# A change to a kernel

A Trainium2 kernel in Tile for eight cores. Each change is traced through the code before it is run; then its result is given, and at the end why.

## The inputs

From the reference program:

~~~python
kernel_name = 'mk_conv_attn_hybrid_d2_conv_nhwc256_r2_bd814d'
~~~

The reference program's inputs, by name, type and shape, before any split over the cores:

~~~text
x: bfloat16 [4, 32, 32, 128]
L0_conv_Wq: bfloat16 [128, 128]
L0_conv_Wk: bfloat16 [128, 128]
L0_conv_Wv: bfloat16 [128, 128]
L0_conv_w_lr: bfloat16 [128]
L0_conv_w_forget: bfloat16 [128]
L0_conv_w_eta: bfloat16 [128]
L0_conv_w1_0: bfloat16 [128, 256]
L0_conv_w2_0: bfloat16 [256, 128]
L0_conv_w1_1: bfloat16 [128, 256]
L0_conv_w2_1: bfloat16 [256, 128]
L1_attn_Wt: bfloat16 [128, 32]
L1_attn_Wx: bfloat16 [128, 32]
L1_attn_bh: bfloat16 [32]
L1_attn_Wa: bfloat16 [32, 1]
L1_attn_ba: bfloat16 [1]
L1_ffn_Wr: bfloat16 [128, 8]
L1_ffn_br: bfloat16 [8]
L1_ffn_ln_g: bfloat16 [8, 128]
L1_ffn_ln_b: bfloat16 [8, 128]
L1_ffn_W1: bfloat16 [8, 128, 512]
L1_ffn_b1: bfloat16 [8, 512]
L1_ffn_W2: bfloat16 [8, 512, 128]
L1_ffn_b2: bfloat16 [8, 128]
~~~

## The kernel

This version passes the check below. Parts that the changes do not touch are left out, as marked.

~~~python
import math
import ml_dtypes
import numpy as np
import concourse.bass as bass
from concourse import mybir
AF = mybir.ActivationFunctionType
ALU = mybir.AluOpType
AX = mybir.AxisListType
BF = mybir.dt.bfloat16
F32 = mybir.dt.float32
PSUM = bass.MemoryType.PSUM
GC1 = math.sqrt(2.0 / math.pi)
GA = 0.044715
NT = 32
NEG = -30000.0
def input_shard_spec():
    return {"x": (("core_a", "core_b"), None, None, None)}
def _consts():
    p = np.arange(128)
    g4 = (p[:, None] // 4 == p[None, :] // 4).astype(np.float32) / 4.0
    lg = np.zeros((128, 4, 128), np.float32)
    for g in range(4):
# ... lines 23 to 33 left out
    for t in range(128):
        for r in range(32):
# ... lines 36 to 38 left out
            if t + o >= 144:
                msk[1, t, r, 3] = NEG
    return cf, cb, msk.reshape(2, 128, 128)
def kernel(tc, ins, outs):
    nc = tc.nc
    pe, ve, ac, gp, sp = nc.tensor, nc.vector, nc.scalar, nc.gpsimd, nc.sync
# ... lines 45 to 52 left out
    def powr(out, in_, pre, e):
        n = in_.shape[0]
        if e not in ph_:
            ph_[e] = cst.tile([128, 8], F32, name="pw%d" % len(ph_))
            gp.memset(ph_[e][:], e)
        if pre is not None:
            ve.tensor_scalar(out, in_, pre[0], None, pre[1])
            in_ = out
        gp.tensor_tensor(out, in_, ph_[e][0:n, 0 : in_.shape[1]], ALU.pow)
    def mm(out, lhsT, rhs, start, stop, skip=False):
        return pe.matmul(out, lhsT, rhs, start=start, stop=stop, skip_group_check=skip)
    with tc.tile_pool(name="cst", bufs=1) as cst:
        eyef = cst.tile([128, 128], F32, name="eyef")
        eyeb = cst.tile([128, 128], BF, name="eyeb")
        band = cst.tile([128, 160], BF, name="band")
        g4 = cst.tile([128, 128], F32, name="g4")
        lg = cst.tile([128, 4, 128], F32, name="lg")
        ind = cst.tile([128, 8, 32], F32, name="ind")
        maskt = cst.tile([128, 32, 4], F32, name="maskt")
        xall = cst.tile([128, 8, 128], BF, name="xall")
        xv = xf.rearrange("(j p) c -> p j c", p=128)
        wkx = cst.tile([128, 131], BF, name="wkx")
        wq = cst.tile([128, 128], BF, name="wq")
        wv = cst.tile([128, 128], BF, name="wv")
        w10 = cst.tile([128, 256], BF, name="w10")
        a_w = cst.tile([128, 2, 128], BF, name="a_w")
        b_w = cst.tile([128, 256], BF, name="b_w")
        d_w = cst.tile([128, 2, 128], BF, name="d_w")
        glp = cst.tile([64, 32, 2, 32], BF, name="glp")
        sp.dma_start(out=xall[:, 0:4, :], in_=xv[:, 0:4, :])
        ac.dma_start(out=xall[:, 4:8, :], in_=xv[:, 4:8, :])
        gp.dma_start(out=eyeb[:], in_=cb_d[:, 0:128])
        sp.dma_start(out=g4[:], in_=cf_d[:, 0:128])
        ac.dma_start(out=wkx[:, 0:128], in_=ins["L0_conv_Wk"][:, :])
# ... lines 87 to 89 left out
        ac.dma_start(out=wv[:], in_=ins["L0_conv_Wv"][:, :])
# ... lines 91 to 94 left out
        sp.dma_start(out=d_w[:], in_=ins["L0_conv_w2_1"].rearrange("(c p) d -> p c d", p=128))
        gp.memset(glp[:], 0.0)
        xown = cst.tile([128, 4, 128], BF, name="xown")
        xwin = cst.tile([128, 5, 128], BF, name="xwin")
        wt4 = cst.tile([128, 32], BF, name="wt4")
        wx4 = cst.tile([128, 32], BF, name="wx4")
        bh4 = cst.tile([128, 1], BF, name="bh4")
        wabd = cst.tile([128, 4], BF, name="wabd")
        w1 = cst.tile([128, 8, 512], BF, name="w1")
        w2 = cst.tile([128, 8, 4, 128], BF, name="w2")
        wr_b = cst.tile([128, 8], BF, name="wr_b")
        br_b = cst.tile([1, 8], BF, name="br_b")
        lngb = cst.tile([8, 2, 128], BF, name="lngb")
        b1r = cst.tile([32, 128], BF, name="b1r")
        b2r = cst.tile([1, 8, 128], BF, name="b2r")
        onesr = cst.tile([1, 128], BF, name="onesr")
# ... lines 111 to 138 left out
        ktok = cst.tile([128, 8, 128], BF, name="ktok")
        kT = cst.tile([128, 1024], BF, name="kT")
        kaT = cst.tile([128, 32, 32], BF, name="kaT")
        nvT = cst.tile([128, 1024], BF, name="nvT")
        xnT = cst.tile([128, 1024], BF, name="xnT")
        gnsb = cst.tile([128, 2], F32, name="gnsb")
        coef = lambda n, w=32: cst.tile([128, w], F32, name=n)
        sT, omf, eta, bt, b2, rb, rb2, soe, ooe = (coef(n) for n in ("sT", "omf", "eta", "bt", "b2", "rb", "rb2", "soe", "ooe"))
        al, bpre = coef("al", 33), coef("bpre", 33)
        kbT = cst.tile([128, 1024], BF, name="kbT")
        kvbT = cst.tile([128, 1024], BF, name="kvbT")
        cc_ = cst.tile([128, 8, 32], F32, name="cc")
        c2 = cst.tile([128, 8, 32], F32, name="c2")
        fw = cst.tile([128, 4, 256], BF, name="fw")
        fws = cst.tile([128, 4, 256], BF, name="fws")
        w1g = cst.tile([128, 8, 512], BF, name="w1g")
        gT = cst.tile([128, 8], F32, name="gT")
        bT = cst.tile([128, 8], BF, name="bT")
        v32 = lambda t: t[:].rearrange("p (t i) -> p t i", i=32)
        bc = lambda c, a, n: c[:, a : a + n, None].to_broadcast([128, n, 32])
        with tc.tile_pool(name="su", bufs=1) as su, tc.tile_pool(name="sups", bufs=1, space=PSUM) as sups:
            st = su.tile([128, 2, 6], F32, name="st")
            pxt = []
            for h in range(2):
                p = sups.tile([128, 512], BF, name="pxt%d" % h)
# ... lines 164 to 167 left out
            mv = su.tile([128, 2], F32, name="mv")
            ve.bn_aggr(mv[:], st[:])
            m2 = su.tile([128, 1], F32, name="m2")
            ve.tensor_tensor(m2[:], mv[:, 0:1], mv[:, 0:1], ALU.mult)
            ve.tensor_tensor(mv[:, 1:2], mv[:, 1:2], m2[:], ALU.add)
            pg = sups.tile([128, 2], F32, name="pg", tag="ps", bufs=1)
            mm(pg[:], g4[:], mv[:], True, True)
            gm = su.tile([128, 2], F32, name="gm")
            ve.tensor_copy(gm[:], pg[:])
            gm2 = su.tile([128, 1], F32, name="gm2")
            ve.tensor_tensor(gm2[:], gm[:, 0:1], gm[:, 0:1], ALU.mult)
            gv = su.tile([128, 1], F32, name="gv")
# ... lines 180 to 184 left out
            th = su.tile([128, 8, 3], F32, name="th")
            ss = su.tile([128, 8], F32, name="ss")
            pw = sups.tile([128, 8, 3], F32, name="pw")
            pks = []
            for h in range(2):
                pk = sups.tile([128, 4, 128], F32, name="pk%d" % h)
# ... lines 191 to 197 left out
            sq = su.tile([128, 4, 128], F32, name="sq")
            ac.activation(sq[:], pks[0][:], AF.Square)
            ve.reduce_sum(ss[:, 0:4], sq[:], AX.X)
            sq1 = su.tile([128, 128], F32, name="sq1")
            for j in range(4):
                ac.activation(sq1[:], pks[1][:, j, :], AF.Square, accum_out=ss[:, 4 + j : 5 + j])
            ac.activation(th[:], pw[:], AF.Tanh, scale=0.5)
            rs = su.tile([128, 8], F32, name="rs")
            powr(rs[:], ss[:], (1e-24, ALU.max), -0.5)
            pco = sups.tile([128, 4, 24], F32, name="pco", tag="ps", bufs=1)
            for g in range(4):
                mm(pco[:, g, :], lg[:, g, :], th[:].rearrange("p j k -> p (j k)"), True, True)
            for h in range(2):
                ve.tensor_tensor(ktok[:, 4 * h : 4 * h + 4, :], pks[h][:], rs[:, 4 * h : 4 * h + 4, None].to_broadcast([128, 4, 128]), ALU.mult)
                pkt = sups.tile([128, 512], BF, name="pkt%d" % h, tag="pkt", bufs=1)
                for j in range(4):
                    pe.transpose(pkt[:, 128 * j : 128 * j + 128], ktok[:, 4 * h + j, :], eyeb[:])
                ac.activation(kT[:, 512 * h : 512 * h + 512], pkt[:], AF.Copy)
            pcv = pco[:].rearrange("p g (j k) -> p k j g", k=3)
            r32 = lambda t: t.rearrange("p (j g) -> p j g", g=4)
            ve.tensor_scalar(r32(eta[:]), pcv[:, 2], 0.5, 2e-5, ALU.add, ALU.max)
            ve.tensor_scalar(r32(omf[:]), pcv[:, 1], -1.0, 0.5, ALU.mult, ALU.add)
            ve.tensor_scalar(r32(sT[:]), pcv[:, 0], 0.5, -0.1 * 2.0 / 4096.0, ALU.add, ALU.mult)
            for h in range(2):
                pv = sups.tile([128, 512], F32, name="pv", tag="pv", bufs=1)
# ... lines 223 to 225 left out
            e0 = su.tile([128, 32], F32, name="e0")
            e1 = su.tile([128, 32], F32, name="e1")
            zer = su.tile([128, 32], F32, name="zer")
# ... lines 229 to 241 left out
            ret = su.tile([128, 32], F32, name="ret")
            ve.reciprocal(ret[:], eta[:])
            def scaled(eng, b):
                s8, c8 = slice(8 * b, 8 * b + 8), slice(256 * b, 256 * b + 256)
                return [
                    lambda: eng.tensor_tensor(kaT[:, s8, :], v32(kT)[:, s8, :], bc(al, 8 * b, 8), ALU.mult),
                    lambda: eng.tensor_tensor(v32(kbT)[:, s8, :], v32(kT)[:, s8, :], bc(rb, 8 * b, 8), ALU.mult),
                    lambda: eng.tensor_tensor(nvT[:, c8], nvT[:, c8], kT[:, c8], ALU.add),
                    lambda: eng.tensor_tensor(v32(kvbT)[:, s8, :], v32(nvT)[:, s8, :], bc(rb, 8 * b, 8), ALU.mult),
                ]
            for f in scaled(ve, 0)[0:2]:
                f()
            ve.tensor_tensor(b2[:], bt[:], bt[:], ALU.mult)
            ve.tensor_tensor(soe[:], sT[:], ret[:], ALU.mult)
            ve.tensor_tensor(ooe[:], omf[:], ret[:], ALU.mult)
            for f in scaled(ve, 0)[2:4]:
# ... lines 258 to 260 left out
            indb = cst.tile([128, 8, 32], F32, name="indb")
            eb = cst.tile([128, 8, 32], F32, name="eb")
            fb = cst.tile([128, 8, 32], F32, name="fb")
            mm_ = cst.tile([128, 8, 32], F32, name="mm_")
# ... lines 265 to 268 left out
            gp.tensor_tensor(indb[:], ind[:], bpre[:, None, 1:33].to_broadcast([128, 8, 32]), ALU.mult)
            ve.tensor_tensor_scan(f2(mm_), f2(eb), f2(indb), 0.0, ALU.mult, ALU.add)
            ve.tensor_tensor_scan(f2(cc_), f2(fb), f2(mm_), 0.0, ALU.mult, ALU.add)
            ve.tensor_tensor(f2(c2), f2(cc_), f2(indb), ALU.subtract)
        ET = mybir.EngineType
        with (
            tc.tile_pool(name="sc", bufs=1) as sc,
            tc.tile_pool(name="scps", bufs=1, space=PSUM) as scps,
            tc.manual_schedule(engines={ET.PE, ET.Activation, ET.DVE, ET.Pool}),
        ):
            gc = sc.tile([128, 8, 1024], BF, name="gc")
            hist = sc.tile([128, 8, 256], BF, name="hist")
            def tk(shape):
                return scps.tile(shape, F32, name="tk", tag="tk", bufs=3)
            def glp_piece(b):
                t0 = max(1, 8 * b)
                n = 8 * b + 8 - t0
                pgl = tk([64, 8, 32])
                for t in range(t0, t0 + n):
                    for c in range(2):
                        mm(pgl[32 * c : 32 * c + 32, t - t0, :], kT[:, 32 * t - 32 : 32 * t], kT[:, 32 * t : 32 * t + 32], True, True)
                def fin():
                    for c in range(2):
                        rw = slice(32 * c, 32 * c + 32)
                        ve.tensor_tensor(
                            glp[rw, t0 : t0 + n, c, :], pgl[rw, 0:n, :], bpre[rw, t0 : t0 + n, None].to_broadcast([32, n, 32]), ALU.mult
                        )
                return fin
            def gram_piece(j, a, n):
                pgc = tk([128, 8, 32])
                mm(pgc[:, 0:n, :].rearrange("p a b -> p (a b)"), kT[:, 128 * j : 128 * j + 128], kT[:, 32 * a : 32 * (a + n)], True, True)
                raw = sc.tile([128, 8, 32], F32, name="graw", tag="graw", bufs=2)
                ac.activation(raw[:, 0:n, :], pgc[:, 0:n, :], AF.Copy)
                gp.tensor_tensor(
                    gc[:, j, 32 * a : 32 * (a + n)].rearrange("p (a b) -> p a b", b=32),
                    raw[:, 0:n, :],
                    c2[:, j, a - 1 : a + n - 1, None].to_broadcast([128, n, 32]),
                    ALU.mult,
                )
            pieces = []
            for t0 in range(0, NT, 8):
                for j in range(8):
                    a = max(t0, 4 * j + 2)
                    if a < t0 + 8:
                        pieces.append((j, a, t0 + 8 - a))
            npiece = 0
            ks = sc.tile([128, 8, 128], BF, name="ks")
            ABT = sc.tile([128, 2, 256], BF, name="ABT0")
            DT = sc.tile([128, 256], BF, name="DT0")
            A, B, D = a_w[:], b_w[:], d_w[:]
            p0 = tk([128, 512])
            p1_ = tk([128, 256])
            for c in range(2):
                mm(p0[:, 128 * c : 128 * c + 128], A[:, c, :], eyeb[:], True, True)
                mm(p0[:, 256 + 128 * c : 384 + 128 * c], B[:, 128 * c : 128 * c + 128], eyeb[:], True, True)
                mm(p1_[:, 128 * c : 128 * c + 128], D[:, c, :], eyeb[:], True, True)
            ac.activation(ABT[:].rearrange("p a b -> p (a b)"), p0[:], AF.Copy)
            ac.activation(DT[:], p1_[:], AF.Copy)
            vA = scps.tile([128, 256], F32, name="vA")[:]
            vB = scps.tile([128, 256], F32, name="vB")[:]
            def newpa():
                return scps.tile([128, 64], F32, name="pa", tag="pa", bufs=1)
            def pa_prefetch(pa, t):
                nh = (t - 2) // 4 + 1 if t >= 2 else 0
                ops = []
                for c in range(2):
                    o = pa[:, 32 * c : 32 * c + 32]
                    ops.append((o, w10[:, 128 * c : 128 * c + 128], kaT[:, t, :], c == 0, t == 0 and c == 1, True))
                for j in range(nh):
                    rows = 32 * ((t - 2) % 4 + 1) if j == nh - 1 else 128
                    for c in range(2):
                        o = pa[:, 32 * c : 32 * c + 32]
                        ops.append((o, hist[0:rows, j, 128 * c : 128 * c + 128], gc[0:rows, j, 32 * t : 32 * t + 32], False, False, True))
                return [lambda a=a: mm(*a) for a in ops]
            def st_(shape, name, dt=BF, bufs=2):
                return sc.tile(shape, dt, name=name, tag=name, bufs=bufs)
            K3 = 1.0 / (3 * GA)
            KAP = 6.0 * GC1 * GA
            glp_piece(0)()
            npiece = 0
            pool_extra = [f for b in range(1, 4) for f in scaled(gp, b)]
            pa = newpa()
            for f in pa_prefetch(pa, 0):
                f()
            flat = lambda x: x if len(x.shape) == 2 else x.rearrange("p a b -> p (a b)")
            todo = lambda n: tail.pop(n)() if n in tail else None
            tail = {}
            U = {"A": flat(A), "B": B, "D": flat(D)}
            us = sc.tile([128, 256], F32, name="us", tag="us", bufs=2)
            ve.tensor_scalar(us[:], U["D"], ooe[:, 0:1], None, ALU.mult)
            vD = None
            for t in range(NT):
                tok = slice(32 * t, 32 * t + 32)
                last = t == NT - 1
                rs_ = (t + 1) % 8 == 0
                g0 = st_([128, 64], "g0")
                ac.activation(g0[:], pa[:], AF.Gelu_apprx_tanh)
                y0 = st_([128, 64], "y0", F32)
                ac.activation(y0[:], pa[:], AF.Square)
                todo("gram")
                fin = glp_piece((t + 4) // 8) if t % 8 == 4 and t < 24 else None
                p1 = scps.tile([128, 32], F32, name="ph", tag="ph", bufs=1)
                mm(p1[:], eyeb[:], kbT[:, tok], True, False)
                for c in range(2):
                    mm(p1[:], U["A"][:, 128 * c : 128 * c + 128], g0[:, 32 * c : 32 * c + 32], False, c == 1)
                h1 = st_([128, 32], "h1")
                ve.tensor_scalar(h1[:], p1[:], b2[:, t : t + 1], None, ALU.mult)
                z0 = st_([128, 64], "z0", F32)
                ve.scalar_tensor_tensor(z0[:], y0[:], 1.0 / GA, pa[:], ALU.add, ALU.mult)
                v0 = st_([128, 64], "v0", F32)
                ve.scalar_tensor_tensor(v0[:], y0[:], K3, g0[:], ALU.add, ALU.mult)
                q0 = st_([128, 64], "q0", F32)
                ve.tensor_scalar(q0[:], v0[:], -0.5 * KAP, 0.5, ALU.mult, ALU.add)
                if fin:
                    fin()
                t1 = tk([32, 256])
                for c in range(2):
                    mm(t1[:, 128 * c : 128 * c + 128], g0[:, 32 * c : 32 * c + 32], eyeb[:], True, True)
                todo("Atr")
                g0t = st_([32, 256], "g0t")
                ac.activation(g0t[:], t1[:], AF.Copy)
                t0 = st_([128, 64], "t0", F32)
                ac.activation(t0[:], z0[:], AF.Tanh, scale=GC1 * GA)
                pb = scps.tile([128, 64], F32, name="pc", tag="pc", bufs=1)
                for c in range(2):
                    mm(pb[:, 32 * c : 32 * c + 32], U["B"][:, 128 * c : 128 * c + 128], h1[:], True, True)
                g1 = st_([128, 64], "g1")
                ac.activation(g1[:], pb[:], AF.Gelu_apprx_tanh)
                y1 = st_([128, 64], "y1", F32)
                ac.activation(y1[:], pb[:], AF.Square)
                todo("Btr")
                todo("Dtr")
                todo("DTc")
                p2 = scps.tile([128, 32], F32, name="ph", tag="ph", bufs=1)
                mm(p2[:], eyeb[:], kvbT[:, tok], True, False)
                for c in range(2):
                    mm(p2[:], U["A"][:, 128 * c : 128 * c + 128], g0[:, 32 * c : 32 * c + 32], False, False)
                for c in range(2):
                    mm(p2[:], U["D"][:, 128 * c : 128 * c + 128], g1[:, 32 * c : 32 * c + 32], False, c == 1)
                v1 = st_([128, 64], "v1", F32)
                ve.scalar_tensor_tensor(v1[:], y1[:], K3, g1[:], ALU.add, ALU.mult)
                z1 = st_([128, 64], "z1", F32)
                ve.scalar_tensor_tensor(z1[:], y1[:], 1.0 / GA, pb[:], ALU.add, ALU.mult)
                t1_ = st_([128, 64], "t1_", F32)
                ac.activation(t1_[:], z1[:], AF.Tanh, scale=GC1 * GA)
                if "ABTc" in tail:
                    ABT = tail["ABTc"]()
                AT, BT = ABT[:, 0, :], ABT[:, 1, :]
                tg = tk([32, 512])
                for c in range(2):
                    mm(tg[:, 128 * c : 128 * c + 128], g1[:, 32 * c : 32 * c + 32], eyeb[:], True, True)
                mm(tg[:, 384:512], h1[:], eyeb[:], True, True)
                pre = []
                if not last:
                    npa = newpa()
                    pre = pa_prefetch(npa, t + 1)
                for f in pre[: min(6, max(2, len(pre) - 2))]:
                    f()
                dh2 = st_([128, 32], "dh2")
                ve.tensor_scalar(dh2[:], p2[:], soe[:, t : t + 1], None, ALU.mult)
                q1 = st_([128, 64], "q1", F32)
                ve.tensor_scalar(q1[:], v1[:], -0.5 * KAP, 0.5, ALU.mult, ALU.add)
                d0 = st_([128, 64], "d0")
                ve.scalar_tensor_tensor(d0[:], t0[:], -1.0, q0[:], ALU.add, ALU.mult)
                pd1 = scps.tile([128, 64], F32, name="pc", tag="pc", bufs=1)
                for c in range(2):
                    mm(pd1[:, 32 * c : 32 * c + 32], DT[:, 128 * c : 128 * c + 128], dh2[:], True, True)
                p3 = scps.tile([128, 32], F32, name="ph", tag="ph", bufs=1)
                mm(p3[:], eyeb[:], dh2[:], True, False)
                mm(tg[:, 256:384], dh2[:], eyeb[:], True, True)
                gdh = st_([32, 512], "gdh")
                ac.activation(gdh[:], tg[:], AF.Copy)
                pd = tk([64, 128])
                mm(pd[:], d0[:], eyeb[:], True, True)
                d0t = st_([64, 128], "d0t")
                ac.activation(d0t[:], pd[:], AF.Identity, bias=bt[0:64, t : t + 1], scale=bt[0:64, t : t + 1])
                late = 2 if len(pre) > 2 else 0
                for f in pre[6 : len(pre) - late]:
                    f()
                e1_ = st_([128, 64], "e1_", F32)
                ve.scalar_tensor_tensor(e1_[:], t1_[:], -1.0, q1[:], ALU.add, ALU.mult)
                da1 = st_([128, 64], "da1")
                ve.scalar_tensor_tensor(da1[:], e1_[:], 1.0, pd1[:], ALU.add, ALU.mult)
                for c in range(2):
                    mm(p3[:], BT[:, 128 * c : 128 * c + 128], da1[:, 32 * c : 32 * c + 32], False, c == 1)
                dh1 = st_([128, 32], "dh1")
                ve.tensor_copy(dh1[:], p3[:])
                th_ = tk([32, 256])
                for c in range(2):
                    mm(th_[:, 128 * c : 128 * c + 128], da1[:, 32 * c : 32 * c + 32], eyeb[:], True, True)
                hd = st_([32, 256], "hd")
                ac.activation(hd[:], th_[:], AF.Copy, scale=rb2[0:32, t : t + 1])
                pd0 = scps.tile([64, 128], F32, name="pc", tag="pc", bufs=1)
                for c in range(2):
                    mm(pd0[32 * c : 32 * c + 32, :], dh1[:], AT[:, 128 * c : 128 * c + 128], True, True)
                td = tk([32, 128])
                mm(td[:], dh1[:], eyeb[:], True, True)
                dh1t = st_([32, 128], "dh1t")
                ac.activation(dh1t[:], td[:], AF.Copy)
                da0 = st_([64, 128], "da0", BF, 4)
                ve.tensor_tensor(da0[:], pd0[:], d0t[:], ALU.mult)
                for o, i in loads[2 * t : 2 * t + 2] if t < NT - 1 else loads[2 * t :]:
                    sp.dma_start(out=o, in_=i)
                for c in range(2):
                    sp.dma_start(
                        out=hist[32 * (t % 4) : 32 * (t % 4) + 32, t // 4, 128 * c : 128 * c + 128],
                        in_=da0[32 * c : 32 * c + 32, :],
                    )
                new = {n: st_([128, 256], "w" + n) for n in "ABD"}
                def upd(v, name):
                    w = new[name]
                    ve.scalar_tensor_tensor(w[:], U[name], ooe[:, t : t + 1], v, ALU.mult, ALU.add)
                    if rs_:
                        ve.tensor_scalar(w[:], w[:], bpre[:, t + 1 : t + 2], None, ALU.mult)
                pgd = tk([128, 256])
                for c in range(2):
                    mm(pgd[:, 128 * c : 128 * c + 128], gdh[:, 128 * c : 128 * c + 128], gdh[:, 256:384], True, True)
                for f in pre[len(pre) - late :] if late else []:
                    f()
                for c in range(2):
                    mm(vA[:, 128 * c : 128 * c + 128], g0t[:, 128 * c : 128 * c + 128], dh1t[:], t == 0 and c == 0, False, True)
                upd(vA, "A")
                vds = st_([128, 256], "vds", F32)
                ac.activation(vds[:], pgd[:], AF.Copy)
                gp.tensor_tensor(new["D"][:], us[:], vds[:], ALU.add)
                if rs_:
                    gp.tensor_scalar(new["D"][:], new["D"][:], bpre[:, t + 1 : t + 2], 0.0, ALU.mult, ALU.add)
                if not last:
                    mm(npa[:], da0[:], glp[:, t + 1].rearrange("p a b -> p (a b)"), False, True, True)
                mm(vB, gdh[:, 384:512], hd[:], t == 0, False, True)
                upd(vB, "B")
                if rs_ and not last:
                    for v in (vA, vB):
                        ac.activation(v, v, AF.Copy, scale=bpre[:, t + 1 : t + 2])
                tail = {}
                if not last:
                    if vD is None:
                        nvD = vds
                    else:
                        nvD = st_([128, 256], "vD", F32)
                        gp.tensor_tensor(nvD[:], vD[:], vds[:], ALU.add)
                    if rs_:
                        sc_ = st_([128, 256], "vD", F32)
                        gp.tensor_scalar(sc_[:], nvD[:], bpre[:, t + 1 : t + 2], 0.0, ALU.mult, ALU.add)
                        nvD = sc_
                    vD = nvD
                    us = st_([128, 256], "us", F32)
                    gp.tensor_scalar(us[:], new["D"][:], ooe[:, t + 1 : t + 2], 0.0, ALU.mult, ALU.add)
                    gp.tensor_tensor(us[:], us[:], vD[:], ALU.add)
                    for f in pool_extra[0:1]:
                        f()
                    del pool_extra[0:1]
                    if t == 10:
                        gp.tensor_tensor(ks[:], ktok[:], cc_[:, :, 31:32].to_broadcast([128, 8, 128]), ALU.mult)
                    hold = {}
                    def tr(p, n, i, new=new):
                        for c in range(2):
                            mm(p[:, 256 * i + 128 * c : 256 * i + 128 * c + 128], new[n][:, 128 * c : 128 * c + 128], eyeb[:], True, True)
                    DT = st_([128, 256], "DT")
                    def Dtr(hold=hold, tr=tr):
                        hold["D"] = tk([128, 256])
                        tr(hold["D"], "D", 0)
                    def DTc(DT=DT, hold=hold, t=t, rs_=rs_):
                        if rs_:
                            ac.activation(DT[:], hold["D"][:], AF.Copy)
                        else:
                            ac.activation(DT[:], hold["D"][:], AF.Copy, scale=b2[:, t + 1 : t + 2])
                    def Atr(tr=tr, hold=hold):
                        hold["p"] = tk([128, 512])
                        tr(hold["p"], "A", 0)
                    def Btr(tr=tr, hold=hold):
                        tr(hold["p"], "B", 1)
                    ABn = st_([128, 2, 256], "ABT")
                    def ABTc(ABn=ABn, hold=hold):
                        ac.activation(ABn[:].rearrange("p a b -> p (a b)"), hold["p"][:], AF.Copy)
                        return ABn
                    tail = {"DTc": DTc, "Dtr": Dtr, "Atr": Atr, "Btr": Btr, "ABTc": ABTc}
                    if npiece < len(pieces):
                        tail["gram"] = lambda a=pieces[npiece]: gram_piece(*a)
                        npiece += 1
                    pa = npa
                U = new
            pf = tk([128, 256])
            for j in range(8):
                mm(pf[:], ks[:, j, :], hist[:, j, :], j == 0, j == 7)
            ve.tensor_copy(fw[:, 1, :], U["A"][:])
            gp.tensor_copy(fw[:, 3, :], U["D"][:])
            ac.activation(fw[:, 2, :], U["B"][:], AF.Copy)
            ve.scalar_tensor_tensor(fw[:, 0, :], w10[:], al[:, 32:33], pf[:], ALU.mult, ALU.add)
        rest(tc, nc, locals())
def rest(tc, nc, L):
    pe, ve, ac, gp, sp = nc.tensor, nc.vector, nc.scalar, nc.gpsimd, nc.sync
    powr = L["powr"]
    mm, ins, outs, cst = L["mm"], L["ins"], L["outs"], L["cst"]
    eyeb, eyef, fw, fws, gnsb = L["eyeb"], L["eyef"], L["fw"], L["fws"], L["gnsb"]
    xown, xwin, wq = L["xown"], L["xwin"], L["wq"]
    NW = 544
    with tc.tile_pool(name="r", bufs=1) as r, tc.tile_pool(name="rps", bufs=1, space=PSUM) as rps:
        big = lambda shape=(128, 512), dt=F32: rps.tile(list(shape), dt, name="big", tag="big", bufs=4)
        acc_ = lambda shape=(128, 512), dt=F32: rps.tile(list(shape), dt, name="acc_", tag="acc_", bufs=4)
        f3 = lambda t: t.rearrange("p a b -> p (a b)")
        mine = r.tile([128, 512], BF, name="mine")
        every = r.tile([128, 8, 512], BF, name="every")
# ... lines 572 to 577 left out
        xwT = r.tile([128, NW], BF, name="xwT")
        ac.activation(xwT[:], pxw[:, 0:NW], AF.Identity, bias=gnsb[:, 1:2], scale=gnsb[:, 0:1])
        qtok = r.tile([128, 5, 128], BF, name="qtok")
        qs = r.tile([128, 5], F32, name="qs")
        qr = r.tile([128, 5], F32, name="qr")
# ... lines 583 to 588 left out
        sq = r.tile([128, 4, 128], F32, name="sq2")
        sq4 = r.tile([32, 128], F32, name="sq4")
        ac.activation(sq[:], pq[:], AF.Square)
        ac.activation(sq4[:], pq4[:], AF.Square, accum_out=qs[0:32, 4:5])
        ve.reduce_sum(qs[:, 0:4], sq[:], AX.X)
        powr(qr[:], qs[:], (1e-24, ALU.max), -0.5)
        lngb, b1r, w1, w1g, gT, bT = L["lngb"], L["b1r"], L["w1"], L["w1g"], L["gT"], L["bT"]
        pgb = big([128, 2, 8], BF)
# ... lines 597 to 602 left out
        b1s = r.tile([128, 32], F32, name="b1s")
# ... lines 604 to 610 left out
        qT = r.tile([128, NW], BF, name="qT")
# ... lines 612 to 618 left out
        b1f = r.tile([128, 32], F32, name="b1f")
        ve.tensor_tensor(b1f[:], pbb[:], b1s[:], ALU.add)
        wrf = r.tile([128, 8], F32, name="wrf")
# ... lines 622 to 624 left out
        brs = r.tile([128, 8], F32, name="brs")
        ve.tensor_copy(brs[:], pbr[:])
        qp = r.tile([128, 192], BF, name="qp")
        gp.memset(qp[:], 0.0)
        mv = r.tile([128, 5, 2], F32, name="mv2")
        ve.memset(mv[:], 1.0)
        qeye = r.tile([128, 128], BF, name="qeye")
        ve.tensor_scalar(qeye[:], eyeb[:], 0.25, None, ALU.mult)
        with tc.collective(replica_groups=[list(range(8))], shared_outs=[every[:]], sems=1) as col:
            (recv,) = col.sems
            col.remote_dma_broadcast_einops(every[:], mine[:], remote_sem=recv, repeat="R p f -> S p R f")
            col.wait_inc(recv, 16, acquire=[every[:]])
        def mean(i, eng):
            pm = big([128, 256])
            for b in range(4):
                mm(pm[:], qeye[:], every[:, 2 * b + i // 2, 256 * (i % 2) : 256 * (i % 2) + 256], b == 0, b == 3)
            if eng is ac:
                ac.activation(fws[:, i, :], pm[:], AF.Copy)
            else:
                ve.tensor_copy(fws[:, i, :], pm[:])
            return fws[:, i, :]
        splits = [(0, 272), (272, 544)]
        def mlp_up(W, src, name):
            g = r.tile([128, 2, NW], BF, name=name)
            for a, b in splits:
                for c in range(2):
                    p = big([128, 272])
                    mm(p[:], W[:, 128 * c : 128 * c + 128], src[:, a:b], True, True)
                    ac.activation(g[:, c, a:b], p[:], AF.Gelu_apprx_tanh)
            return g
        W10 = mean(0, ac)
        A = mean(1, ve)
        g0 = mlp_up(W10, qT, "mg0")
        B = mean(2, ve)
        h1 = r.tile([128, NW], BF, name="mh1")
        for a, b in splits:
            p = big([128, 272])
            mm(p[:], eyeb[:], qT[:, a:b], True, False)
            for c in range(2):
                mm(p[:], A[:, 128 * c : 128 * c + 128], g0[:, c, a:b], False, c == 1)
            ve.tensor_copy(h1[:, a:b], p[:])
        D = mean(3, ve)
        g1 = mlp_up(B, h1, "mg1")
        dum = r.tile([1, 2], F32, name="dum")
        ac.activation(dum[0:1, 0:1], g1[0:1, 1, NW - 1 : NW], AF.Exp)
        pX = acc_([128, 4, 128])
        pX4 = acc_([32, 128])
        pO = [acc_([128, 2, 128]) for _ in range(2)]
        def tok_sum(dst, a, n, lhs_x, x_in, first, close):
            mm(dst, lhs_x, x_in, first, False, True)
            mm(dst, h1[:, a : a + n], eyeb[:], False, False, True)
            for c in range(2):
                mm(dst, g1[:, c, a : a + n], D[:, 128 * c : 128 * c + 128], False, close and c == 1, True)
        for w in range(5):
            n = wn[w]
            dst = pX[:, w, :] if w < 4 else pX4[:]
            tok_sum(dst, 128 * w, n, eyeb[0:n, 0:n], xwin[0:n, w, :], w in (0, 4), True)
        for g in range(4):
            tok_sum(pO[g // 2][:, g % 2, :], 16 + 128 * g, 128, eyeb[:], xown[:, g, :], g % 2 == 0, False)
        xlw = r.tile([128, 5, 128], BF, name="xlw")
        st = r.tile([128, 5, 6], F32, name="st2")
        rsd = r.tile([128, 5], F32, name="rsd")
        nmr = r.tile([128, 5], F32, name="nmr")
# ... lines 688 to 704 left out
        xlT = r.tile([128, NW], BF, name="xlT")
# ... lines 706 to 712 left out
        kk = r.tile([128, 160], BF, name="kk")
        ve.tensor_scalar(qp[:, 31:159], pqa[:], L["bh4"][:, 0:1], None, ALU.add)
        ac.activation(kk[:], pka[:], AF.Copy)
        R = 192
        H = r.tile([128, 32, R], BF, name="H")
        T = r.tile([128, 32, 128], BF, name="T")
        pe_ = big([128, 32, 4])
        def sub_ap(t, off, dims):
            a = t[:]
            return bass.AP(a.tensor, a.offset + off, [list(a.ap[0])] + dims)
        def hadd(eng, r0, n):
            dst = sub_ap(H, r0 * (R + 1), [[R + 1, n], [32, 5], [1, 32]])
            i0 = sub_ap(qp, r0, [[1, n], [32, 5], [1, 32]])
            i1 = sub_ap(kk, r0, [[1, n], [32, 5], [0, 32]])
            eng.tensor_tensor(dst, i0, i1, ALU.add)
# ... lines 728 to 732 left out
        em = r.tile([128, 32, 4], F32, name="em")
        ve.tensor_tensor(f3(em[:]), f3(pe_[:]), f3(L["maskt"][:]), ALU.add)
        mx = r.tile([128, 4], F32, name="mx")
        ve.reduce_max(mx[:], em[:].rearrange("p r g -> p g r"), AX.X)
        ve.tensor_tensor(em[:], em[:], mx[:, None, :].to_broadcast([128, 32, 4]), ALU.subtract)
        exs = r.tile([128, 32, 4], F32, name="exs")
        ac.activation(f3(exs[:]), f3(em[:]), AF.Exp)
        ac.activation(dum[0:1, 1:2], exs[0:1, 0, 0:1], AF.Gelu)
        sm = r.tile([128, 4], F32, name="sm")
        ve.reduce_sum(sm[:], exs[:].rearrange("p r g -> p g r"), AX.X)
        rsm = r.tile([128, 4], F32, name="rsm")
        ve.reciprocal(rsm[:], sm[:])
        aw = r.tile([128, 4, 32], BF, name="aw")
        ve.tensor_tensor(aw[:], exs[:].rearrange("p r g -> p g r"), rsm[:, :, None].to_broadcast([128, 4, 32]), ALU.mult)
        st3 = r.tile([128, 4, 6], F32, name="st3")
        mv3 = r.tile([128, 4, 2], F32, name="mv3")
        bandv = L["band"][:].rearrange("p (a b) -> p a b", b=32)
        for h in range(2):
            ad = r.tile([128, 2, 5, 32], BF, name="ad", tag="ad", bufs=2)
# ... lines 752 to 762 left out
            at = r.tile([128, 2, 2, 128], BF, name="at", tag="at", bufs=2)
            ac.activation(at[:, 0], pat[:, 0], AF.Copy)
            ve.tensor_copy(at[0:32, 1], pat[0:32, 1])
            for g in range(2):
                mm(pO[h][:, g, :], at[:, 0, g, :], xlw[:, 2 * h + g, :], False, False, True)
                mm(pO[h][:, g, :], at[0:32, 1, g, :], xlw[0:32, 2 * h + g + 1, :], False, True, True)
            for g in range(2):
                ve.bn_stats(st3[:, 2 * h + g, :], pO[h][:, g, :])
                ve.bn_aggr(mv3[:, 2 * h + g, :], st3[:, 2 * h + g, :])
        var = f3(mv3[:, :, 1:2])
        r12 = r.tile([128, 4], F32, name="r12")
        r1 = r.tile([128, 4], F32, name="r1")
        t12 = r.tile([128, 4], F32, name="t12")
        ir2 = r.tile([128, 4], F32, name="ir2")
# ... lines 777 to 780 left out
        xn = r.tile([128, 4, 128], F32, name="xn")
        x3 = r.tile([128, 4, 128], F32, name="x3")
        xnTb = r.tile([128, 512], BF, name="xnTb")
        xnTf = r.tile([128, 512], F32, name="xnTf")
        for h in range(2):
            pxn = big([128, 256])
            for g in range(2):
                G = 2 * h + g
# ... lines 789 to 797 left out
        omine = [r.tile([128, 2, 128], BF, name="omine%d" % i) for i in range(2)]
        we = r.tile([128, 4, 8], F32, name="we")
        def up(e):
            hs = []
            for c in range(4):
                p = big([128, 512])
                mm(p[:], w1g[:, e, 128 * c : 128 * c + 128], xnTb[:], True, True)
                h = r.tile([128, 512], BF, name="h", tag="h", bufs=8)
                ac.activation(h[:], p[:], AF.Gelu, bias=b1f[:, 4 * e + c : 4 * e + c + 1])
                hs.append(h)
            return hs
        def router():
            plg = acc_([128, 4, 8])
            for g in range(4):
                mm(plg[:, g, :], xnTf[:, 128 * g : 128 * g + 128], wrf[:], True, True)
            lo = r.tile([128, 4, 8], F32, name="lo")
            ve.tensor_tensor(lo[:], plg[:], ir2[:, :, None].to_broadcast([128, 4, 8]), ALU.mult)
            ve.tensor_tensor(lo[:], lo[:], brs[:, None, :].to_broadcast([128, 4, 8]), ALU.add)
            m8 = r.tile([128, 4, 8], F32, name="m8")
            for g in range(4):
                ve.max(m8[:, g, :], lo[:, g, :])
            mid = r.tile([128, 4], F32, name="mid")
            ve.tensor_tensor(mid[:], f3(m8[:, :, 0:1]), f3(m8[:, :, 1:2]), ALU.add)
            u = r.tile([128, 4, 8], F32, name="u")
            ve.scalar_tensor_tensor(u[:], mid[:, :, None].to_broadcast([128, 4, 8]), -0.5, lo[:], ALU.mult, ALU.add)
            ac.activation(f3(u[:]), f3(u[:]), AF.Tanh)
            sel = r.tile([128, 4, 8], F32, name="sel")
# ... lines 825 to 827 left out
        for e in range(8):
# ... lines 829 to 831 left out
            po = acc_([128, 4, 128])
            mm(po[:], L["onesr"][:], L["b2r"][0:1, e, None, :].to_broadcast([1, 4, 128]), True, False, True)
            for g in range(4):
                for c in range(4):
                    mm(po[:, g, :], hs[c][:, 128 * g : 128 * g + 128], w2[:, e, c, :], False, c == 3, True)
            nacc = r.tile([128, 4, 128], F32, name="acc", tag="acc", bufs=2)
            for g in range(4):
# ... lines 839 to 841 left out
        allo = [r.tile([128, 8, 256], BF, name="allo%d" % i) for i in range(2)]
# ... lines 843 to 852 left out
~~~

## The check

Each version is built for the chip and then run in the instruction-level simulator with its race detector on. The run must end, and the outputs must be finite and agree with the reference within bounds. A version can fail by a data race, a semaphore race, a deadlock, NaN or inf, wrong values, a read of memory that it has not written, or a refusal by the build. The simulator fills memory that was never written with NaN and refuses most reads of bytes that still belong to an earlier tile. Tile gives a tile its slot at its first write; tiles of one tag take their slots in the order in which the code first writes them, while other ready work may be reordered; a deadlock over slots is found when the kernel is built.

## Change 1, to the kernel above

~~~diff
--- before.py
+++ after.py
@@ -327,7 +327,7 @@
             vA = scps.tile([128, 256], F32, name="vA")[:]
             vB = scps.tile([128, 256], F32, name="vB")[:]
             def newpa():
-                return scps.tile([128, 64], F32, name="pa", tag="pa", bufs=1)
+                return scps.tile([128, 512], F32, name="pa", tag="pa", bufs=1)[:]
             def pa_prefetch(pa, t):
                 nh = (t - 2) // 4 + 1 if t >= 2 else 0
                 ops = []
@@ -340,6 +340,11 @@
                         o = pa[:, 32 * c : 32 * c + 32]
                         ops.append((o, hist[0:rows, j, 128 * c : 128 * c + 128], gc[0:rows, j, 32 * t : 32 * t + 32], False, False, True))
                 return [lambda a=a: mm(*a) for a in ops]
+            def fill(tile, n):
+                while n > 0:
+                    w = min(n, 384)
+                    mm(tile[:, 128 : 128 + w], eyeb[:], ktok[:, 0:3, :].rearrange("p a b -> p (a b)")[:, 0:w], False, False, True)
+                    n -= w
             def st_(shape, name, dt=BF, bufs=2):
                 return sc.tile(shape, dt, name=name, tag=name, bufs=bufs)
             K3 = 1.0 / (3 * GA)
@@ -362,19 +367,21 @@
                 last = t == NT - 1
                 rs_ = (t + 1) % 8 == 0
                 g0 = st_([128, 64], "g0")
-                ac.activation(g0[:], pa[:], AF.Gelu_apprx_tanh)
+                ac.activation(g0[:], pa[:, 0:64], AF.Gelu_apprx_tanh)
                 y0 = st_([128, 64], "y0", F32)
-                ac.activation(y0[:], pa[:], AF.Square)
+                ac.activation(y0[:], pa[:, 0:64], AF.Square)
                 todo("gram")
                 fin = glp_piece((t + 4) // 8) if t % 8 == 4 and t < 24 else None
-                p1 = scps.tile([128, 32], F32, name="ph", tag="ph", bufs=1)
-                mm(p1[:], eyeb[:], kbT[:, tok], True, False)
-                for c in range(2):
-                    mm(p1[:], U["A"][:, 128 * c : 128 * c + 128], g0[:, 32 * c : 32 * c + 32], False, c == 1)
+                p1_ = scps.tile([128, 512], F32, name="ph", tag="ph", bufs=1)
+                p1 = p1_[:, 0:32]
+                mm(p1, eyeb[:], kbT[:, tok], True, False)
+                fill(p1_, 320)
+                for c in range(2):
+                    mm(p1, U["A"][:, 128 * c : 128 * c + 128], g0[:, 32 * c : 32 * c + 32], False, c == 1)
                 h1 = st_([128, 32], "h1")
-                ve.tensor_scalar(h1[:], p1[:], b2[:, t : t + 1], None, ALU.mult)
+                ve.tensor_scalar(h1[:], p1, b2[:, t : t + 1], None, ALU.mult)
                 z0 = st_([128, 64], "z0", F32)
-                ve.scalar_tensor_tensor(z0[:], y0[:], 1.0 / GA, pa[:], ALU.add, ALU.mult)
+                ve.scalar_tensor_tensor(z0[:], y0[:], 1.0 / GA, pa[:, 0:64], ALU.add, ALU.mult)
                 v0 = st_([128, 64], "v0", F32)
                 ve.scalar_tensor_tensor(v0[:], y0[:], K3, g0[:], ALU.add, ALU.mult)
                 q0 = st_([128, 64], "q0", F32)
@@ -389,26 +396,30 @@
                 ac.activation(g0t[:], t1[:], AF.Copy)
                 t0 = st_([128, 64], "t0", F32)
                 ac.activation(t0[:], z0[:], AF.Tanh, scale=GC1 * GA)
-                pb = scps.tile([128, 64], F32, name="pc", tag="pc", bufs=1)
+                pb_ = scps.tile([128, 512], F32, name="pc", tag="pc", bufs=1)
+                pb = pb_[:, 0:64]
+                fill(pb_, 256)
                 for c in range(2):
                     mm(pb[:, 32 * c : 32 * c + 32], U["B"][:, 128 * c : 128 * c + 128], h1[:], True, True)
                 g1 = st_([128, 64], "g1")
-                ac.activation(g1[:], pb[:], AF.Gelu_apprx_tanh)
+                ac.activation(g1[:], pb, AF.Gelu_apprx_tanh)
                 y1 = st_([128, 64], "y1", F32)
-                ac.activation(y1[:], pb[:], AF.Square)
+                ac.activation(y1[:], pb, AF.Square)
                 todo("Btr")
                 todo("Dtr")
                 todo("DTc")
-                p2 = scps.tile([128, 32], F32, name="ph", tag="ph", bufs=1)
-                mm(p2[:], eyeb[:], kvbT[:, tok], True, False)
-                for c in range(2):
-                    mm(p2[:], U["A"][:, 128 * c : 128 * c + 128], g0[:, 32 * c : 32 * c + 32], False, False)
-                for c in range(2):
-                    mm(p2[:], U["D"][:, 128 * c : 128 * c + 128], g1[:, 32 * c : 32 * c + 32], False, c == 1)
+                p2_ = scps.tile([128, 512], F32, name="ph", tag="ph", bufs=1)
+                p2 = p2_[:, 0:32]
+                mm(p2, eyeb[:], kvbT[:, tok], True, False)
+                for c in range(2):
+                    mm(p2, U["A"][:, 128 * c : 128 * c + 128], g0[:, 32 * c : 32 * c + 32], False, False)
+                fill(p2_, 256)
+                for c in range(2):
+                    mm(p2, U["D"][:, 128 * c : 128 * c + 128], g1[:, 32 * c : 32 * c + 32], False, c == 1)
                 v1 = st_([128, 64], "v1", F32)
                 ve.scalar_tensor_tensor(v1[:], y1[:], K3, g1[:], ALU.add, ALU.mult)
                 z1 = st_([128, 64], "z1", F32)
-                ve.scalar_tensor_tensor(z1[:], y1[:], 1.0 / GA, pb[:], ALU.add, ALU.mult)
+                ve.scalar_tensor_tensor(z1[:], y1[:], 1.0 / GA, pb, ALU.add, ALU.mult)
                 t1_ = st_([128, 64], "t1_", F32)
                 ac.activation(t1_[:], z1[:], AF.Tanh, scale=GC1 * GA)
                 if "ABTc" in tail:
@@ -425,16 +436,19 @@
                 for f in pre[: min(6, max(2, len(pre) - 2))]:
                     f()
                 dh2 = st_([128, 32], "dh2")
-                ve.tensor_scalar(dh2[:], p2[:], soe[:, t : t + 1], None, ALU.mult)
+                ve.tensor_scalar(dh2[:], p2, soe[:, t : t + 1], None, ALU.mult)
                 q1 = st_([128, 64], "q1", F32)
                 ve.tensor_scalar(q1[:], v1[:], -0.5 * KAP, 0.5, ALU.mult, ALU.add)
                 d0 = st_([128, 64], "d0")
                 ve.scalar_tensor_tensor(d0[:], t0[:], -1.0, q0[:], ALU.add, ALU.mult)
-                pd1 = scps.tile([128, 64], F32, name="pc", tag="pc", bufs=1)
+                pd1_ = scps.tile([128, 512], F32, name="pc", tag="pc", bufs=1)
+                pd1 = pd1_[:, 0:64]
+                fill(pd1_, 384 + 32 * max(0, 16 - len(pre)))
                 for c in range(2):
                     mm(pd1[:, 32 * c : 32 * c + 32], DT[:, 128 * c : 128 * c + 128], dh2[:], True, True)
-                p3 = scps.tile([128, 32], F32, name="ph", tag="ph", bufs=1)
-                mm(p3[:], eyeb[:], dh2[:], True, False)
+                p3_ = scps.tile([128, 512], F32, name="ph", tag="ph", bufs=1)
+                p3 = p3_[:, 0:32]
+                mm(p3, eyeb[:], dh2[:], True, False)
                 mm(tg[:, 256:384], dh2[:], eyeb[:], True, True)
                 gdh = st_([32, 512], "gdh")
                 ac.activation(gdh[:], tg[:], AF.Copy)
@@ -448,11 +462,12 @@
                 e1_ = st_([128, 64], "e1_", F32)
                 ve.scalar_tensor_tensor(e1_[:], t1_[:], -1.0, q1[:], ALU.add, ALU.mult)
                 da1 = st_([128, 64], "da1")
-                ve.scalar_tensor_tensor(da1[:], e1_[:], 1.0, pd1[:], ALU.add, ALU.mult)
-                for c in range(2):
-                    mm(p3[:], BT[:, 128 * c : 128 * c + 128], da1[:, 32 * c : 32 * c + 32], False, c == 1)
+                ve.scalar_tensor_tensor(da1[:], e1_[:], 1.0, pd1, ALU.add, ALU.mult)
+                fill(p3_, 320)
+                for c in range(2):
+                    mm(p3, BT[:, 128 * c : 128 * c + 128], da1[:, 32 * c : 32 * c + 32], False, c == 1)
                 dh1 = st_([128, 32], "dh1")
-                ve.tensor_copy(dh1[:], p3[:])
+                ve.tensor_copy(dh1[:], p3)
                 th_ = tk([32, 256])
                 for c in range(2):
                     mm(th_[:, 128 * c : 128 * c + 128], da1[:, 32 * c : 32 * c + 32], eyeb[:], True, True)
@@ -494,7 +509,8 @@
                 if rs_:
                     gp.tensor_scalar(new["D"][:], new["D"][:], bpre[:, t + 1 : t + 2], 0.0, ALU.mult, ALU.add)
                 if not last:
-                    mm(npa[:], da0[:], glp[:, t + 1].rearrange("p a b -> p (a b)"), False, True, True)
+                    fill(npa, 256)
+                    mm(npa[:, 0:64], da0[:], glp[:, t + 1].rearrange("p a b -> p (a b)"), False, True, True)
                 mm(vB, gdh[:, 384:512], hd[:], t == 0, False, True)
                 upd(vB, "B")
                 if rs_ and not last:
~~~

### Trace

1. The diff, hunk by hunk.
- `newpa`: tag "pa" grows from [128, 64] to [128, 512] F32 and returns an AP.
- `fill(tile, n)`: matmuls of `eyeb` by `ktok` into columns 128 up to 512, start False, stop False, group check skipped.
- `pa` readers: `g0`, `y0`, `z0` now read `pa[:, 0:64]`.
- `p1_`: tag "ph", 512 columns, `p1` its first 32; `fill(p1_, 320)` after the opening matmul.
- `pb_`: tag "pc", 512 columns, `pb` its first 64; `fill(pb_, 256)` before the B matmuls.
- `p2_`: as `p1_`, with `fill(p2_, 256)` inside the group.
- `pd1_`: tag "pc"; `fill(pd1_, 384 + 32 * max(0, 16 - len(pre)))` before the DT matmuls.
- `p3_`: tag "ph"; `fill(p3_, 320)` before the BT matmuls.
- `npa`: `fill(npa, 256)` before the `da0` by `glp` matmul, whose output becomes `npa[:, 0:64]`.

2. Does PSUM still fit? A row of 512 F32 values is 2048 bytes, one bank. Tags: `tk` with three slots, `vA`, `vB`, `pa`, `ph`, `pc`, eight banks in all. Smaller tiles were already padded to a bank, so the sum remains eight of eight.

3. Shapes in `fill`. `ktok` is [128, 8, 128]; `[:, 0:3, :]` rearranged is [128, 384], cut to `w`. The output `tile[:, 128 : 128 + w]` ends at 512 for w = 384, inside the bank. At t = 0, `len(pre)` is 2, so `pd1_` gets 384 + 448 = 832: widths 384, 384, 64. At t = 16, the prefetch for 17 has nh = 15 // 4 + 1 = 4 and 10 operations: 384 + 192 = 576, widths 384, 192. At t = 31, `pre` is empty: 896, widths 384, 384, 128. All are legal, K is 128, both operands are BF in SBUF and the output is F32 in PSUM.

4. Who writes the operands? `ktok[:, 4h:4h+4, :]` is written by `ve.tensor_tensor` for both h in setup, and `eyeb` by a DMA on GpSimd. `ktok` belongs to `cst`, which is still open, and nothing in the scan writes it. Its values are normalised keys, finite.

5. Names. The new `p1_` reuses the name of the earlier `p1_ = tk([128, 256])`, whose only reader is `ac.activation(DT[:], p1_[:], AF.Copy)`, issued before the loop. `pa[:, 32 * c : ...]` and `npa[:, 0:64]` slice an AP. `pb`, `p1`, `p2`, `p3`, `pd1` became APs and every printed use lost its `[:]` or slices the AP. `pd0` keeps its own [64, 128] tile of tag "pc". Nothing dangles.

6. Can a fill damage the partial sum beside it? In `p1_`, the first matmul has start True on columns 0:32 and clears the whole bank's bits over four quadrants, then sets bits 0:32. The fill finds columns 128:448 clear, overwrites, sets those. Its start is False, so the Trainium skill's PSUM page has it clear no bits: `p1` keeps its bits and the two A matmuls add. The same holds for `p2_` (fill between the A pair and the D pair) and `p3_`. For `npa`, `pa_prefetch` opens with start at c == 0 and all of `pre` has been issued before the fill: at t = 0 both entries in the first slice, later the `late` pair just before. The needed sums survive.

7. `pd1_` opens with a fill, before any start in that tile. Which bits does it meet? The slot last held `pb_`, whose second matmul, start True on columns 32:64, cleared the bank on all quadrants. Columns 128:512 are clear, so the first width-384 fill overwrites and the second adds finite data. The DT matmuls then start afresh.

8. `pb_` also opens with a fill. For t at least 1 the previous tenant is `pd0`: c = 0 cleared quadrant 0, c = 1 cleared quadrant 1. Quadrants 2 and 3 were cleared by the second DT matmul of `pd1_`. Columns 128:384 are therefore clear everywhere and get overwritten.

9. At t = 0, `pb_` is the first tenant of tag "pc", on a bank that `sups` used. The `sups` tags printed are pxt0, pxt1, ps, pw, pk0, pk1, pkt, pv: eight banks, so none is virgin if those tiles fill one each. Does the fill add onto stale bytes there? On a bank whose last matmul had start True over 128 partitions, only that group's columns keep bits: `pco` touches 96 columns at most, none in 128:384. A transpose clears bits too. A 512-column group such as `pv` could leave 128:384 set, and then the fill would accumulate onto an earlier tile's bytes. The matmuls of `pv` and `pk` are in lines left out. What such a fill produces lies in columns 128:384 of `pb_`, which no instruction reads: `g1`, `y1`, `z1` take 0:64. The B matmuls start True, so columns 0:64 are clean. Only a refusal of the accumulate itself could matter; the printed lines do not force one.

10. Deadlock and slots. In `tc.manual_schedule` PE keeps code order. `fill(pb_, ...)` stands directly before the B matmuls, so the slot is claimed behind the same reader, `da0` of the previous step. `fill(pd1_, ...)` needs `g1`, `y1`, `z1` done, exactly what the DT matmuls needed; none of these depends on a later PE instruction. `fill(p3_, 320)` claims nothing new. `npa` was claimed earlier by `pre`. No cycle forms.

11. Races. Fills run on PE only, as do the other writers of those banks, and matmuls complete in program order. Readers on ScalarE and VectorE come after the last PE write of each tile, and Tile serialises same-bank pairs within a tensor. The open group left by stop False in the fills is skipped by the check, as `vA` shows with stop False throughout. No unordered pair appears.

12. Weighing. Every result column keeps its start, its adds and its readers. The riskiest new access is the first `fill(pb_, 256)`, start False on a fresh tile; it is closed for values by the start True B matmuls and the reads limited to 0:64, with a residual chance of a refused read there. The forecast is a pass.

Verdict before the run: it passes the check (chance of passing: 67 in 100).

### Result

The version read memory that it had not written, or went out of bounds.

~~~text
concourse.bass_interp.WorkerFailure: Worker process crashed during simulation: 1 (exit code 1), 2 (exit code 1), 3 (exit code 1), 4 (exit code 1), 5 (exit code 1), 6 (exit code 1), 7 (exit code 1), 8 (exit code 1)
Worker 1 raised RuntimeError: Attempt to read data for psum tensor pc_388 (id: 20) accessed memory that's potentially conflicting with
- pv_275 (line 222, id: 11)
(The other workers' errors are in this exception's `raised`, and on stderr.)
~~~

## Trying a fix

Step 9 names it: `pc_388` is `pb_`, line 222 allocates `pv_275`, and `fill(pb_, 256)` with start False adds onto pv's bytes. One repair is to make fills that open a tile overwrite. The same slip in `pd1_`, masked by its predecessor's starts, is mended too.

~~~diff
--- before.py
+++ after.py
@@ -341,8 +341,8 @@
                         ops.append((o, hist[0:rows, j, 128 * c : 128 * c + 128], gc[0:rows, j, 32 * t : 32 * t + 32], False, False, True))
                 return [lambda a=a: mm(*a) for a in ops]
-            def fill(tile, n):
+            def fill(tile, n, opens=False):
                 while n > 0:
                     w = min(n, 384)
-                    mm(tile[:, 128 : 128 + w], eyeb[:], ktok[:, 0:3, :].rearrange("p a b -> p (a b)")[:, 0:w], False, False, True)
+                    mm(tile[:, 128 : 128 + w], eyeb[:], ktok[:, 0:3, :].rearrange("p a b -> p (a b)")[:, 0:w], opens, opens, True)
                     n -= w
             def st_(shape, name, dt=BF, bufs=2):
@@ -399,5 +399,5 @@
                 pb_ = scps.tile([128, 512], F32, name="pc", tag="pc", bufs=1)
                 pb = pb_[:, 0:64]
-                fill(pb_, 256)
+                fill(pb_, 256, True)
                 for c in range(2):
                     mm(pb[:, 32 * c : 32 * c + 32], U["B"][:, 128 * c : 128 * c + 128], h1[:], True, True)
@@ -444,5 +444,5 @@
                 pd1_ = scps.tile([128, 512], F32, name="pc", tag="pc", bufs=1)
                 pd1 = pd1_[:, 0:64]
-                fill(pd1_, 384 + 32 * max(0, 16 - len(pre)))
+                fill(pd1_, 384 + 32 * max(0, 16 - len(pre)), True)
                 for c in range(2):
                     mm(pd1[:, 32 * c : 32 * c + 32], DT[:, 128 * c : 128 * c + 128], dh2[:], True, True)
~~~

Start True clears the bank's bits on all four quadrants, so both opening fills overwrite and read no earlier bytes. They precede the B and DT matmuls, so no needed sum is lost. The fills inside `p1_`, `p2_`, `p3_` and `npa` keep start False behind a start in their own tile. Counts, slots and space stay as they were. A later fault hidden by the crash at the first `pb_` is the remaining risk, and a pass is likely. Chance of passing: 88 in 100.

The patched version passed the check.

The pass confirms that fills which overwrite cure the refused read; the patched version was not run on a chip. All fills stay at their places and widths, and no wait is added. The second and later widths in `pd1_` now overwrite instead of adding, in columns that nothing reads. The `pd1_` hunk guards an access that earlier starts already kept clear, and no run tested it alone. The printed code shows no other fill that opens a tile.

## Why change 1 failed

The Trainium skill's PSUM page decides the case: a matmul without `first_mm` accumulates where the written-bit is set, so it reads its destination there. Before the change, every matmul into a "pc" tile (B, DT and AT) had start True and overwrote whatever the bank held.

On a chip the fill would sum stale values into columns 128:384, which nothing reads; `pb` reads 0:64 after a start True. Only the checker objects.

The trace in hindsight. Step 9 went wrong. It found the mechanism, "the fill would accumulate onto an earlier tile's bytes", and named `pv`, then leaned on "no instruction reads" those columns and set a refusal aside. The accumulate is itself the read, and the check text says that most reads of an earlier tile's bytes are refused. The step did not need the left-out lines to see the risk: its own count of eight setup tags is enough to take all eight banks, so "pc" had to fall on a bank with a setup tenant. Which tenant it was, only the run shows. The matmuls of `pv` are left out; that they left bits set in these columns is read from the refusal.

Step 12 then kept the refusal as a residual chance. Step 8 holds for t of at least 1, and step 7 for every t, because earlier start True matmuls on the bank leave the fill columns clear; neither covers the first tenant.

Step 6 holds: in `p1_`, `p2_`, `p3_` and `npa` a start True in the same tile comes before the fill. The patched version leaves these fills with start False and passes.

To carry over. When a matmul with start False becomes the first write of a PSUM tile, check which bits the bank's earlier tenant left set: the accumulate reads the destination, so the simulator can refuse it even if no later instruction uses those columns.
